# A change to a kernel

A Trainium2 kernel in raw Bass for eight cores. Each change is traced through the code before it is run; then its result is given, and at the end why.

## The inputs

From the reference program:

~~~python
kernel_name = 'mk_seq_postln_d1_jaxref_1024_cbb286'
def setup_inputs(seed: int = 0):
    np.random.seed(seed)
    _w = jnp.asarray
    def _L0_attn_setup():
        import jax, jax.numpy as jnp
        import numpy as np
        D_IN, W_POS = (1024, 128)
        POS2_, POS3_, SCR4_ = (144, 272, 403)
        B, S = (4, 4096)
        def _make_params():
            w_q = np.zeros((W_POS + 1, D_IN), dtype=np.float32)
            b_q = -np.ones(W_POS + 1, dtype=np.float32)
            for k in range(W_POS):
                w_q[k, POS3_ + k] = 2.0
            b_q[W_POS] = 1.0
            w_k = np.zeros((W_POS + 1, D_IN), dtype=np.float32)
            b_k = -np.ones(W_POS + 1, dtype=np.float32)
            for k in range(W_POS):
                w_k[k, POS2_ + k] = 2.0
            b_k[W_POS] = 0.0
            w_v = np.zeros((D_IN, D_IN), dtype=np.float32)
            b_v = np.zeros(D_IN, dtype=np.float32)
            b_v[SCR4_] = 1.0
            k_0 = np.zeros(W_POS + 1, dtype=np.float32)
            k_0[W_POS] = float(W_POS - 1)
            v_0 = np.zeros(D_IN, dtype=np.float32)
            return {k: jnp.asarray(v) for k, v in dict(w_q=w_q, b_q=b_q, w_k=w_k, b_k=b_k, w_v=w_v, b_v=b_v, k_0=k_0, v_0=v_0).items()}
        key = jax.random.key(seed)
        inp = {'x': jax.random.normal(key, (B, S, D_IN), dtype=jnp.float32)}
        inp.update(_make_params())
        return inp
    _L0_attn_in = _L0_attn_setup()
    def _L0_ffn_setup():
        import jax, jax.numpy as jnp
        import numpy as np
        ALPHA = 1.0
        key = jax.random.key(seed)
        ks = jax.random.split(key, 7)
        B, S, IN, OUT = (8, 8192, 1024, 1024)
        RANK, DDIM, UDIM = (4, 100, 50)
        return {'hidden_states': jax.random.normal(ks[0], (B, S, IN), dtype=jnp.float32), 'W': jax.random.normal(ks[1], (OUT, IN), dtype=jnp.float32) * 0.02, 'b': jax.random.normal(ks[2], (OUT,), dtype=jnp.float32) * 0.02, 'lora_down': jax.random.normal(ks[3], (RANK, DDIM), dtype=jnp.float32) * 0.1, 'lora_up': jax.random.normal(ks[4], (UDIM, RANK), dtype=jnp.float32) * 0.1, 'down_aux': jax.random.normal(ks[5], (DDIM, IN), dtype=jnp.float32) * 0.03, 'up_aux': jax.random.normal(ks[6], (OUT, UDIM), dtype=jnp.float32) * 0.03}
    _L0_ffn_in = _L0_ffn_setup()
    _d = {
        "L0_attn_x": _L0_attn_in["x"],
        "L0_attn_w_q": _L0_attn_in["w_q"],
        "L0_attn_b_q": _L0_attn_in["b_q"],
        "L0_attn_w_k": _L0_attn_in["w_k"],
        "L0_attn_b_k": _L0_attn_in["b_k"],
        "L0_attn_w_v": _L0_attn_in["w_v"],
        "L0_attn_b_v": _L0_attn_in["b_v"],
        "L0_attn_k_0": _L0_attn_in["k_0"],
        "L0_attn_v_0": _L0_attn_in["v_0"],
        "L0_ffn_W": _L0_ffn_in["W"],
        "L0_ffn_b": _L0_ffn_in["b"],
        "L0_ffn_lora_down": _L0_ffn_in["lora_down"],
        "L0_ffn_lora_up": _L0_ffn_in["lora_up"],
        "L0_ffn_down_aux": _L0_ffn_in["down_aux"],
        "L0_ffn_up_aux": _L0_ffn_in["up_aux"],
    }
    _x0 = _d["L0_attn_x"]
    _d["L0_attn_x"] = jax.random.normal(jax.random.fold_in(jax.random.key(seed), 1), (8, 2048, 1024), dtype=_x0.dtype)
    del _x0
    return _d
~~~

## The kernel

This version passes the check below. Parts that the changes do not touch are left out, as marked.

~~~python
# ... lines 1 to 5 stand in the diff
F32 = mybir.dt.float32
BF16 = mybir.dt.bfloat16
AX = mybir.AxisListType.X
OP = mybir.AluOpType
AF = mybir.ActivationFunctionType
S = 2048
D = 1024
NT = 16
ND = 8
EPS = 1e-5
WQ = 288
NS = 8
NWARM = 18
NFILL = 4
VU = ([(t, 0) for t in range(8)] + [(t, 1) for t in range(8)]
      + [(t, n) for t in range(8, NT) for n in range(2)])
VBANK = [u % 8 for u in range(16)] + [4 + u % 4 for u in range(8)] + [4 + u % 2 for u in range(8)]
VPREV = [max([p for p in range(u) if VBANK[p] == VBANK[u]], default=-1) for u in range(32)]
def build_nc():
    nc = bass.Bass("TRN2", target_bir_lowering=False)
    x_d = nc.dram_tensor("x", [S, D], F32, kind="ExternalInput")
    xP_d = nc.dram_tensor("xP", [16, 128, 1024], F32, kind="ExternalInput")
    wqkP_d = nc.dram_tensor("wqkP", [2, 128, 4 * WQ], F32, kind="ExternalInput")
# ... lines 29 to 45 stand in the diff
    def region(nbytes):
        off = top[0]
        top[0] += (nbytes + 31) // 32 * 32
        return off
    XT = at("XT", ND * S, BF16, region(ND * S * 2))
    WV = at("WV", ND * D, BF16, region(ND * D * 2))
    WQK = at("WQK", ND * WQ, BF16, region(ND * WQ * 2))
    o_stg = region(49152)
    STG = [at(f"stg{i}", 1024, F32, o_stg + i * 4096) for i in range(12)]
    PT = [at(f"pt{i}", S, BF16, o_stg + i * 4096) for i in range(4)]
    RING = [at(f"ring{i}", D, F32, o_stg + 16384 + i * 4096) for i in range(NS)]
    VH = at("VH", NT * D, BF16, region(NT * D * 2))
    QT = at("QT", S, BF16, region(S * 2))
    KT = at("KT", S, BF16, region(S * 2))
    QR = at("QR", S, BF16, region(S * 2))
    KE = at("KE", 512, BF16, region(1024))
    P = [at(f"p{i}", S, BF16, region(S * 2)) for i in range(2)]
    o_we = region(ND * D * 2)
    WEFF = at("WEFF", ND * D, BF16, o_we)
    WQS = at("WQS", ND * WQ, F32, o_we)
    X1B = [at(f"x1b{i}", D, BF16, region(D * 2)) for i in range(2)]
    o_x1t = region(4 * D * 2)
    X1T = [at(f"x1t{i}", D, BF16, o_x1t + i * D * 2) for i in range(4)]
    DAB = at("DAB", D, BF16, o_x1t)
    UAB = at("UAB", D, BF16, o_x1t + D * 2)
    BVB = at("BVB", D, F32, region(D * 4))
    V0B = at("V0B", D, F32, region(D * 4))
# ... lines 73 to 85 stand in the diff
    NM = at("NM", 16, F32, region(64))
    PS = at("PS", 16, F32, region(64))
# ... lines 88 to 94 stand in the diff
    R1 = at("R1", 16, F32, region(64))
    NM1 = at("NM1", 16, F32, region(64))
    MV2 = at("MV2", 32, F32, region(128))
    MN2 = at("MN2", 16, F32, region(64))
    LN2 = at("LN2", 16, F32, region(64))
    R2 = at("R2", 16, F32, region(64))
    NM2 = at("NM2", 16, F32, region(64))
    assert top[0] <= nc.sbuf_usable_end, top[0]
    PB = nc.alloc_psum_tensor("PB", [128, 4096], F32)
    def bank(b, n=1):
        return PB[:, b * 512:(b + n) * 512]
    sem = nc.alloc_semaphore
# ... lines 107 to 131 stand in the diff
        def _(sy):
            def load_x(k, slot):
                sy.dma_start(STG[slot][:, :], xP_d[k, :, :]).then_inc(q_xp[k], 16)
            def load_wv(k, slot):
                sy.dma_start(STG[slot][:, :], wvP_d[k, :, :]).then_inc(q_wv[k], 16)
            for p in range(4):
                load_x(p, p)
                load_wv(p, 4 + p)
            for p in range(4):
                load_x(4 + p, 8 + p)
            for p in range(4):
                sy.wait_ge(a_xp, p + 1)
                load_wv(4 + p, p)
            for h in range(2):
                sy.dma_start(WQS[:, 4 * h * WQ:4 * (h + 1) * WQ],
                             wqkP_d[h, :, :]).then_inc(q_wqk[h], 16)
            sy.dma_start(BCOL[:, :], bcols_d[:, :]).then_inc(q_bcol, 16)
            for p in range(4):
                sy.wait_ge(v_wv, p + 1)
                load_x(8 + p, 4 + p)
# ... lines 152 to 158 stand in the diff
            def p_transpose(j):
                sy.wait_ge(a_exp, j + 1)
                if j >= 4:
                    sy.wait_ge(t_pv, 2 * (j - 4) + 2)
# ... lines 163 to 182 stand in the diff
                    sy.dma_start(RING[i - 4][:, :],
# ... lines 184 to 196 stand in the diff
        def _(te):
            def warm(n):
                for _ in range(n):
                    te.matmul(bank(7), WZ[:, 0:128], WZ[:, :], start=True, stop=True)
            def qk(sc):
                bq, bk = (2, 3) if sc % 2 == 1 else (0, 1)
                if sc == 0:
                    te.wait_ge(a_wqk, 2)
                    te.wait_ge(v_v, 10)
                elif sc == 1:
                    te.wait_ge(v_v, 12)
                elif sc == 2:
                    te.wait_ge(a_qk, 2)
                else:
                    te.wait_ge(v_xp, 8)
                    te.wait_ge(a_qk, 4)
                for c in range(ND):
                    rhs = XT[:, c * S + sc * 512:c * S + (sc + 1) * 512]
                    iq = te.matmul(bank(bq), WQK[:, c * WQ:c * WQ + 128], rhs,
                                   start=(c == 0), stop=(c == ND - 1))
                    ik = te.matmul(bank(bk), WQK[:, c * WQ + 128:c * WQ + 256], rhs,
                                   start=(c == 0), stop=(c == ND - 1))
                iq.then_inc(t_qk, 1)
                ik.then_inc(t_qk, 1)
            def vmm(u, c):
                t, n = VU[u]
                return te.matmul(bank(VBANK[u]),
                                 XT[:, c * S + t * 128:c * S + (t + 1) * 128],
                                 WV[:, c * D + n * 512:c * D + (n + 1) * 512],
                                 start=(c == 0), stop=(c == ND - 1))
            def vblocks(us, p):
# ... lines 228 to 231 left out
                else:
                    for u in us:
                        vmm(u, 6)
                        vmm(u, 7).then_inc(t_v, 1)
            def vfirst():
                for p in range(4):
                    te.wait_ge(a_xp, p + 1)
                    te.wait_ge(v_wv, p + 1)
# ... lines 240 to 242 left out
                for p in range(4):
                    te.wait_ge(v_xp, p + 1)
                    vblocks(range(4, 8), p)
                for p in range(4):
                    te.wait_ge(a_wv, p + 1)
                    if p == 0:
                        for c in (0, 1):
                            for u in range(8, 12):
                                if c == 0:
                                    te.wait_ge(v_v, u - 7)
                                vmm(u, c)
                        for c in (0, 1):
                            for u in range(12, 16):
                                if c == 0:
                                    te.wait_ge(v_v, u - 7)
                                vmm(u, c)
                    else:
                        vblocks(range(8, 16), p)
            def vunit(u):
                te.wait_ge(v_v, VPREV[u] + 1)
                for c in range(ND):
                    ins = vmm(u, c)
                ins.then_inc(t_v, 1)
            def e2():
                te.wait_ge(a_qk, 6)
                for c in range(ND):
                    for n in range(4):
                        ins = te.matmul(PB[32 * n:32 * n + 32, 0:512],
                                        WQK[:, c * WQ + 256:c * WQ + 288],
                                        XT[:, c * S + n * 512:c * S + (n + 1) * 512],
# ... lines 273 to 315 stand in the diff
                if c == 0:
                    te.wait_ge(a_lora, 1)
                    te.wait_ge(v_v, 24)
# ... lines 319 to 326 stand in the diff
                    te.wait_ge(q_pt[i % 2], 16 * (i // 2 + 1))
                te.wait_ge(v_y, 2 * (i - 1) + n + 1) if i >= 1 else te.wait_ge(v_v, 31 + n)
                for c in range(NT):
                    ins = te.matmul(bank(4 + n), PT[i % 4][:, c * 128:(c + 1) * 128],
                                    VH[:, c * D + n * 512:c * D + (n + 1) * 512],
                                    start=(c == 0), stop=(c == NT - 1))
                ins.then_inc(t_pv, 1)
            def ffn(i, n):
                if n == 0:
                    te.wait_ge(q_x1t[i % 2], 16 * (i // 2 + 1))
                if i == 0:
                    te.wait_ge(v_weff, ND)
                else:
                    te.wait_ge(v_z, 2 * (i - 1) + n + 1)
                for c in range(ND):
                    ins = te.matmul(bank(6 + n), X1T[i % 4][:, c * 128:(c + 1) * 128],
# ... lines 343 to 348 stand in the diff
            qk(0)
            qk(1)
            te.wait_ge(a_xp, 8)
            vunit(16)
            qk(2)
            vunit(17)
            qk(3)
            vunit(18)
# ... lines 357 to 369 stand in the diff
            vunit(26)
            ct(1)
            vunit(27)
            vunit(28)
            scores(1)
            vunit(29)
            ct(2)
            vunit(30)
            ct(3)
            vunit(31)
            for i in range(NT):
                if i + 2 < NT:
                    scores(i + 2)
                pv(i, 0)
                if i < 2:
                    ct(4 + 2 * i)
# ... lines 386 to 397 stand in the diff
            ve.memset(EPSC[:, :], EPS / 4).then_inc(v_init, 1)
            def cast_wv(k):
                h, p = divmod(k, 4)
                ve.wait_ge(q_wv[k], 16)
                ve.tensor_copy(
                    WV[:, :].rearrange("p (c w) -> p c w",
                                       c=ND)[:, 2 * p:2 * p + 2, h * 512:(h + 1) * 512],
                    STG[4 + k][:, :].rearrange("p (c w) -> p c w", c=2)).then_inc(v_wv, 1)
            def cast_x(k, slot):
                sc, p = divmod(k, 4)
                ve.wait_ge(q_xp[k], 16)
                ve.tensor_copy(
                    XT[:, :].rearrange("p (c w) -> p c w",
                                       c=ND)[:, 2 * p:2 * p + 2, sc * 512:(sc + 1) * 512],
                    STG[slot][:, :].rearrange("p (c w) -> p c w", c=2)).then_inc(v_xp, 1)
            def vevac(u):
                t, n = VU[u]
                ve.wait_ge(t_v, u + 1)
                ve.tensor_copy(VH[:, t * D + n * 512:t * D + (n + 1) * 512],
# ... lines 417 to 422 stand in the diff
                                 negate=True).then_inc(v_nm, 1)
            def row_sum(j):
                ve.wait_ge(a_ps, j + 1)
                ve.tensor_scalar(LS[:, j:j + 1], LACC[:, j:j + 1], PS[:, j:j + 1], 2.0,
                                 OP.add, OP.mult)
                ve.drain()
                ve.reciprocal(RLH[:, j:j + 1], LS[:, j:j + 1]).then_inc(v_rl, 1)
            def y_half(i, n):
                sl = slice(n * 512, (n + 1) * 512)
                ve.wait_ge(t_pv, 2 * i + n + 1)
                if n == 0:
                    ve.wait_ge(g_xs, i + 1)
                ve.scalar_tensor_tensor(RING[i % NS][:, sl], bank(4 + n), RLH[:, i:i + 1],
                                        RING[i % NS][:, sl], OP.mult, OP.add).then_inc(v_y, 1)
                ve.drain()
# ... lines 438 to 447 stand in the diff
                    ve.wait_ge(q_w, 128)
                ve.tensor_tensor(WEFF[:, c * D:(c + 1) * D], bank(6, 2),
                                 WEFF[:, c * D:(c + 1) * D], OP.add).then_inc(v_weff, 1)
            def z_half(i, n):
                sl = slice(n * 512, (n + 1) * 512)
                ve.wait_ge(t_ffn, 2 * i + n + 1)
                if n == 0:
                    ve.wait_ge(g_yb, i + 1)
                ve.tensor_tensor(RING[i % NS][:, sl], RING[i % NS][:, sl], bank(6 + n),
                                 OP.add).then_inc(v_z, 1)
                ve.drain()
# ... lines 459 to 468 stand in the diff
                cast_x(4 + p, 8 + p)
                vevac(p)
            for u in range(4, 16):
                vevac(u)
            for p in range(4):
# ... lines 474 to 482 stand in the diff
            vevac(26)
            weff(1)
            row_sum(0)
            vevac(27)
            vevac(28)
            smax(1)
            vevac(29)
            weff(2)
            vevac(30)
            weff(3)
            row_sum(1)
            vevac(31)
            for i in range(NT):
                if i + 2 < NT:
                    smax(i + 2)
                y_half(i, 0)
                if i < 2:
                    weff(4 + 2 * i)
                if i + 2 < NT:
                    row_sum(i + 2)
                y_half(i, 1)
# ... lines 504 to 517 stand in the diff
            def cast_wqk(h):
                ac.wait_ge(q_wqk[h], 16)
                ac.activation(WQK[:, 4 * h * WQ:4 * (h + 1) * WQ],
                              WQS[:, 4 * h * WQ:4 * (h + 1) * WQ], AF.Copy).then_inc(a_wqk, 1)
            def cast_wv(k):
                h, p = divmod(k, 4)
                ac.wait_ge(q_wv[k], 16)
                ac.activation(
                    WV[:, :].rearrange("p (c w) -> p c w",
                                       c=ND)[:, 2 * p:2 * p + 2, h * 512:(h + 1) * 512],
                    STG[p][:, :].rearrange("p (c w) -> p c w", c=2), AF.Copy).then_inc(a_wv, 1)
            def cast_x(k, slot):
                sc, p = divmod(k, 4)
                ac.wait_ge(q_xp[k], 16)
                ac.activation(
                    XT[:, :].rearrange("p (c w) -> p c w",
                                       c=ND)[:, 2 * p:2 * p + 2, sc * 512:(sc + 1) * 512],
                    STG[slot][:, :].rearrange("p (c w) -> p c w", c=2),
                    AF.Copy).then_inc(a_xp, 1)
            def qk_evac(sc):
                bq, bk = (2, 3) if sc % 2 == 1 else (0, 1)
                if sc == 0:
                    ac.wait_ge(q_bcol, 16)
                ac.wait_ge(t_qk, 2 * sc + 2)
                ac.activation(QT[:, sc * 512:(sc + 1) * 512], bank(bq), AF.Identity,
                              bias=BCOL[:, 0:1], scale=1.0).then_inc(a_qk, 1)
                ac.activation(KT[:, sc * 512:(sc + 1) * 512], bank(bk), AF.Identity,
                              bias=BCOL[:, 1:2], scale=1.0).then_inc(a_qk, 1)
            def pexp(j):
                ac.wait_ge(v_nm, j + 1)
                if j >= 2:
                    ac.wait_ge(q_pt[j % 2], 16 * (j // 2))
                ac.activation(P[j % 2][:, :], bank(0, 4), AF.Exp, bias=NM[:, j:j + 1], scale=1.0,
                              accum_out=LACC[:, j:j + 1]).then_inc(a_exp, 1)
                ac.activation(PS[:, j:j + 1], M2[:, 2 * j + 1:2 * j + 2], AF.Exp,
                              bias=NM[:, j:j + 1], scale=1.0).then_inc(a_ps, 1)
            def rstd1(i):
                ac.wait_ge(v_ag1, i + 1)
                ac.activation(LN1[:, i:i + 1], MV1[:, 2 * i + 1:2 * i + 2], AF.Ln,
                              bias=EPSC[:, :], scale=1.0).then_inc(a_ln1, 1)
                ac.wait_ge(a_ln1, i + 1)
# ... lines 559 to 564 stand in the diff
                ac.wait_ge(a_n1, i + 1)
                if i >= 2:
                    ac.wait_ge(q_x1t[i % 2], 16 * (i // 2))
                ac.activation(X1B[i % 2][:, :], RING[i % NS][:, :], AF.Identity,
                              bias=NM1[:, i:i + 1], scale=R1[:, i:i + 1]).then_inc(a_x1b, 1)
            def rstd2(i):
                ac.wait_ge(v_ag2, i + 1)
                ac.activation(LN2[:, i:i + 1], MV2[:, 2 * i + 1:2 * i + 2], AF.Ln,
                              bias=EPSC[:, :], scale=1.0).then_inc(a_ln2, 1)
                ac.wait_ge(a_ln2, i + 1)
# ... lines 575 to 593 stand in the diff
                cast_wv(4 + p)
            for h in range(2):
                cast_wqk(h)
            for p in range(4):
                cast_x(8 + p, 4 + p)
            for sc in range(4):
                qk_evac(sc)
# ... lines 601 to 632 stand in the diff
            g.dma_start(DAB[0:100, :], da_d[:, :]).then_inc(q_lora, 16)
            g.dma_start(UAB[0:50, :], uaT_d[:, :]).then_inc(q_lora, 16)
            g.dma_start(LDB[0:100, :], ldT_d[:, :]).then_inc(q_lora, 16)
            g.dma_start(LUB[0:50, :], lu_d[:, :]).then_inc(q_lora, 16)
            for i in range(NS):
                g.dma_start(RING[i][:, :], x_d[i * 128:(i + 1) * 128, :]).then_inc(q_x[i], 16)
            def add_bv(i):
                g.wait_ge(q_x[i], 16)
                g.tensor_tensor(RING[i % NS][:, :], RING[i % NS][:, :], BVB[:, :],
                                OP.add).then_inc(g_xb, 1)
            def add_sink(i):
                add_bv(i)
                g.wait_ge(v_rl, i + 1)
                if i >= 1:
                    g.wait_ge(g_xs, i)
                g.tensor_scalar(VT[:, :], V0B[:, :], PS[:, i:i + 1], RLH[:, i:i + 1],
                                OP.mult, OP.mult).then_inc(g_vt, 1)
                g.wait_ge(g_vt, i + 1)
                g.wait_ge(g_xb, i + 1)
                g.tensor_tensor(RING[i % NS][:, :], RING[i % NS][:, :], VT[:, :],
                                OP.add).then_inc(g_xs, 1)
            def add_bias(i):
                g.wait_ge(a_x1b, i + 1)
                g.tensor_scalar(RING[i % NS][:, :], RING[i % NS][:, :], R1[:, i:i + 1],
                                NM1[:, i:i + 1], OP.mult, OP.add).then_inc(g_x1, 1)
                g.wait_ge(g_x1, i + 1)
                g.tensor_tensor(RING[i % NS][:, :], RING[i % NS][:, :], BB[:, :],
                                OP.add).then_inc(g_yb, 1)
            g.wait_ge(q_v0b, 16)
            g.wait_ge(q_bvb, 16)
            g.tensor_tensor(V0B[:, :], V0B[:, :], BVB[:, :], OP.subtract).then_inc(g_dv, 1)
            g.wait_ge(g_dv, 1)
            g.tensor_scalar(BVB[:, :], BVB[:, :], 0.5, None, OP.mult).then_inc(g_dv, 1)
            g.wait_ge(g_dv, 2)
            g.wait_ge(q_bb, 16)
            add_sink(0)
            for i in range(NT):
                if i >= 1:
                    add_bias(i - 1)
                if i + 1 < NT:
                    add_sink(i + 1)
            add_bias(NT - 1)
    return nc
_NC_CACHE = {}
def pieces(a, blocks):
    v = a.reshape(blocks, 512, 4, 2, 128).transpose(0, 2, 4, 3, 1)
    return np.ascontiguousarray(v.reshape(blocks * 4, 128, 1024))
def kernel(**inp):
    x = np.ascontiguousarray(np.asarray(inp["L0_attn_x"], dtype=np.float32))
    wq = np.asarray(inp["L0_attn_w_q"], dtype=np.float32)
    bq = np.asarray(inp["L0_attn_b_q"], dtype=np.float32)
    wk = np.asarray(inp["L0_attn_w_k"], dtype=np.float32)
    bk = np.asarray(inp["L0_attn_b_k"], dtype=np.float32)
    wv = np.asarray(inp["L0_attn_w_v"], dtype=np.float32)
    bv = np.asarray(inp["L0_attn_b_v"], dtype=np.float32)
    k0 = np.asarray(inp["L0_attn_k_0"], dtype=np.float32)
    v0 = np.asarray(inp["L0_attn_v_0"], dtype=np.float32)
    W = np.asarray(inp["L0_ffn_W"], dtype=np.float32)
    b = np.asarray(inp["L0_ffn_b"], dtype=np.float32)
    ld = np.asarray(inp["L0_ffn_lora_down"], dtype=np.float32)
    lu = np.asarray(inp["L0_ffn_lora_up"], dtype=np.float32)
    da = np.asarray(inp["L0_ffn_down_aux"], dtype=np.float32)
    ua = np.asarray(inp["L0_ffn_up_aux"], dtype=np.float32)
# ... lines 696 to 729 stand in the diff
    nc = _NC_CACHE["nc"]
    in_maps = []
    for core in range(8):
        m = dict(common)
        m["x"] = np.ascontiguousarray(x[core])
        m["xP"] = pieces(x[core], 4)
        in_maps.append(m)
    res = run_bass_kernel_spmd(nc, in_maps, core_ids=list(range(8)))
    out = np.stack([np.asarray(res.results[core]["out"]) for core in range(8)], axis=0)
    return out.astype(np.float32)
~~~

## The check

Each version is built for the chip and then run in the instruction-level simulator with its race detector on. The run must end, and the outputs must be finite and agree with the reference within bounds. A version can fail by a data race, a semaphore race, a deadlock, NaN or inf, wrong values, a read of memory that it has not written, or a refusal by the build. The simulator fills memory that was never written with NaN and refuses most reads of bytes that still belong to an earlier tile.

## Change 1, to the kernel above

~~~diff
--- before.py
+++ after.py
@@ -1,5 +1,4 @@
 import numpy as np
-import ml_dtypes
 import concourse.bass as bass
 import concourse.mybir as mybir
 from concourse.bass_utils import run_bass_kernel_spmd
@@ -29,17 +28,18 @@
     bcols_d = nc.dram_tensor("bcols", [128, 3], F32, kind="ExternalInput")
     wvP_d = nc.dram_tensor("wvP", [8, 128, 1024], F32, kind="ExternalInput")
     bvb_d = nc.dram_tensor("bvb", [128, D], F32, kind="ExternalInput")
-    k0m_d = nc.dram_tensor("k0m", [128, 1], F32, kind="ExternalInput")
-    k0e_d = nc.dram_tensor("k0e", [2, 1], F32, kind="ExternalInput")
+    k0m_d = nc.dram_tensor("k0m", [128, 32], F32, kind="ExternalInput")
+    k0e_d = nc.dram_tensor("k0e", [128, 32], F32, kind="ExternalInput")
     v0b_d = nc.dram_tensor("v0b", [128, D], F32, kind="ExternalInput")
     bb_d = nc.dram_tensor("bb", [128, D], F32, kind="ExternalInput")
     WT_d = nc.dram_tensor("WT", [D, D], F32, kind="ExternalInput")
     da_d = nc.dram_tensor("da", [100, D], F32, kind="ExternalInput")
     uaT_d = nc.dram_tensor("uaT", [50, D], F32, kind="ExternalInput")
-    ldT_d = nc.dram_tensor("ldT", [100, 4], F32, kind="ExternalInput")
-    lu_d = nc.dram_tensor("lu", [50, 4], F32, kind="ExternalInput")
-    sel_d = nc.dram_tensor("sel", [128, 512], BF16, kind="ExternalInput")
+    ldT_d = nc.dram_tensor("ldT", [100, 32], F32, kind="ExternalInput")
+    lu_d = nc.dram_tensor("lu", [50, 32], F32, kind="ExternalInput")
     out_d = nc.dram_tensor("out", [S, D], F32, kind="ExternalOutput")
+    qrow_d = nc.dram_tensor("qrow", [4, 512], BF16, kind="Internal")
+    sink_d = nc.dram_tensor("sink", [4, 512], F32, kind="Internal")
     top = [16512]
     def at(name, cols, dt, off):
         return nc.alloc_sbuf_tensor_at(name, [128, cols], dt, offset=off)
@@ -73,13 +73,13 @@
     BB = at("BB", D, F32, region(D * 4))
     VT = at("VT", D, F32, region(D * 4))
     AB = at("AB", D, BF16, region(D * 2))
-    UB = at("UB", D, BF16, region(D * 2))
-    LDB = at("LDB", 4, BF16, region(32))
-    LUB = at("LUB", 4, BF16, region(32))
-    SEL = at("SEL", 512, BF16, region(1024))
+    UB = at("UB", 512, BF16, region(1024))
+    LDB = at("LDB", 32, BF16, region(64))
+    LUB = at("LUB", 32, BF16, region(64))
+    SK = at("SK", 512, F32, region(2048))
     WZ = at("WZ", 512, BF16, region(1024))
-    K0M = at("K0M", 1, BF16, region(32))
-    K0E = at("K0E", 1, BF16, region(32))
+    K0M = at("K0M", 32, BF16, region(64))
+    K0E = at("K0E", 32, BF16, region(64))
     BCOL = at("BCOL", 3, F32, region(32))
     EPSC = at("EPSC", 1, F32, region(32))
     M2 = at("M2", 32, F32, region(128))
@@ -88,7 +88,7 @@
     LACC = at("LACC", 16, F32, region(64))
     LS = at("LS", 16, F32, region(64))
     RLH = at("RLH", 16, F32, region(64))
-    ST = at("ST", 24, F32, region(96))
+    ST = at("ST", 36, F32, region(160))
     MV1 = at("MV1", 32, F32, region(128))
     MN1 = at("MN1", 16, F32, region(64))
     LN1 = at("LN1", 16, F32, region(64))
@@ -107,25 +107,26 @@
     q_wqk = [sem(f"q_wqk{i}") for i in range(2)]
     q_xp = [sem(f"q_xp{i}") for i in range(16)]
     q_wv = [sem(f"q_wv{i}") for i in range(8)]
-    q_bcol, q_bvb, q_v0b, q_bb, q_k0, q_sel = (
-        sem(n) for n in ("q_bcol", "q_bvb", "q_v0b", "q_bb", "q_k0", "q_sel"))
+    q_bcol, q_bvb, q_v0b, q_bb, q_k0, q_qrow, q_qr, q_srow, q_sk = (
+        sem(n) for n in ("q_bcol", "q_bvb", "q_v0b", "q_bb", "q_k0", "q_qrow", "q_qr",
+                                "q_srow", "q_sk"))
     q_lora, q_w = sem("q_lora"), sem("q_w")
     q_pt = [sem(f"q_pt{i}") for i in range(2)]
     q_x1t = [sem(f"q_x1t{i}") for i in range(2)]
     q_x = [sem(f"q_x{i}") for i in range(NT)]
     q_out = [sem(f"q_out{i}") for i in range(NS)]
-    t_qk, t_e2, t_qr, t_sink, t_v, t_s = (
-        sem(n) for n in ("t_qk", "t_e2", "t_qr", "t_sink", "t_v", "t_s"))
+    t_qk, t_e2, t_sink, t_v, t_s = (sem(n) for n in ("t_qk", "t_e2", "t_sink", "t_v", "t_s"))
     t_lora, t_ct, t_pv, t_ffn = (sem(n) for n in ("t_lora", "t_ct", "t_pv", "t_ffn"))
-    v_init, v_xp, v_wv, v_v, v_sink, v_nm = (
-        sem(n) for n in ("v_init", "v_xp", "v_wv", "v_v", "v_sink", "v_nm"))
+    v_init, v_xp, v_wv, v_v, v_nm = (
+        sem(n) for n in ("v_init", "v_xp", "v_wv", "v_v", "v_nm"))
     v_rl, v_y, v_ag1, v_weff, v_z, v_ag2 = (
         sem(n) for n in ("v_rl", "v_y", "v_ag1", "v_weff", "v_z", "v_ag2"))
-    a_wqk, a_wv, a_xp, a_qk, a_e2, a_qr, a_exp, a_ps = (
-        sem(n) for n in ("a_wqk", "a_wv", "a_xp", "a_qk", "a_e2", "a_qr", "a_exp", "a_ps"))
+    a_wqk, a_wv, a_xp, a_qk, a_e2, a_sk, a_exp, a_ps = (
+        sem(n) for n in ("a_wqk", "a_wv", "a_xp", "a_qk", "a_e2", "a_sk", "a_exp", "a_ps"))
     a_lora, a_ln1, a_r1, a_n1, a_x1b, a_ln2, a_r2, a_n2, a_out = (
         sem(n) for n in ("a_lora", "a_ln1", "a_r1", "a_n1", "a_x1b", "a_ln2", "a_r2", "a_n2",
                          "a_out"))
+    v_mn1, v_mn2, v_out = (sem(n) for n in ("v_mn1", "v_mn2", "v_out"))
     g_dv, g_xb, g_vt, g_xs, g_x1, g_yb = (sem(n) for n in ("g_dv", "g_xb", "g_vt", "g_xs", "g_x1", "g_yb"))
     with nc.Block() as blk:
         @blk.sync
@@ -152,7 +153,6 @@
             for p in range(4):
                 sy.wait_ge(v_xp, p + 1)
                 load_x(12 + p, 8 + p)
-            sy.dma_start(SEL[:, :], sel_d[:, :]).then_inc(q_sel, 16)
             sy.dma_start(V0B[:, :], v0b_d[:, :]).then_inc(q_v0b, 16)
             sy.dma_start(BVB[:, :], bvb_d[:, :]).then_inc(q_bvb, 16)
             sy.dma_start(BB[:, :], bb_d[:, :]).then_inc(q_bb, 16)
@@ -163,20 +163,19 @@
                 sy.dma_start_transpose(PT[j % 4][:, :].rearrange("p (c q) -> p c q", c=NT),
                                        P[j % 2][:, :]).then_inc(q_pt[j % 2], 16)
             def store(k):
-                if k < NT - 1:
-                    sy.wait_ge(a_out, k + 1)
-                    sy.dma_start(out_d[k * 128:(k + 1) * 128, :],
-                                 RING[k % NS][:, :]).then_inc(q_out[k % NS], 16)
-                else:
-                    for n in range(2):
-                        sy.wait_ge(a_out, k + 1 + n)
-                        sy.dma_start(out_d[k * 128:(k + 1) * 128, n * 512:(n + 1) * 512],
-                                     RING[k % NS][:, n * 512:(n + 1) * 512]
-                                     ).then_inc(q_out[k % NS], 16)
+                sy.wait_ge(a_out, k + 1)
+                sy.dma_start(out_d[k * 128:(k + 1) * 128, :],
+                             RING[k % NS][:, :]).then_inc(q_out[k % NS], 16)
+            def x1_transpose(i):
+                sy.wait_ge(a_x1b, i + 1)
+                if i >= 4:
+                    sy.wait_ge(t_ffn, 2 * (i - 4) + 2)
+                sy.dma_start_transpose(X1T[i % 4][:, :].rearrange("p (c q) -> p c q", c=ND),
+                                       X1B[i % 2][:, :]).then_inc(q_x1t[i % 2], 16)
             p_transpose(0)
             p_transpose(1)
             for i in range(NT):
-                if i >= 3:
+                if 3 <= i < NT - 1:
                     store(i - 3)
                 if 4 <= i < 12:
                     sy.wait_ge(q_out[i - 4], 16)
@@ -184,13 +183,12 @@
                                  x_d[(i + 4) * 128:(i + 5) * 128, :]).then_inc(q_x[i + 4], 16)
                 if i + 2 < NT:
                     p_transpose(i + 2)
-                sy.wait_ge(a_x1b, i + 1)
-                if i >= 4:
-                    sy.wait_ge(t_ffn, 2 * (i - 4) + 2)
-                sy.dma_start_transpose(X1T[i % 4][:, :].rearrange("p (c q) -> p c q", c=ND),
-                                       X1B[i % 2][:, :]).then_inc(q_x1t[i % 2], 16)
-            for k in range(NT - 3, NT):
+                x1_transpose(i)
+            for k in range(NT - 4, NT - 1):
                 store(k)
+            sy.wait_ge(a_out, NT)
+            sy.dma_start(out_d[(NT - 1) * 128:NT * 128, 0:512],
+                         RING[NS - 1][:, 0:512]).then_inc(q_out[NS - 1], 16)
             for r in range(NS):
                 sy.wait_ge(q_out[r], 48 if r == NS - 1 else 32)
         @blk.tensor
@@ -273,43 +271,44 @@
                                         start=(c == 0), stop=(c == ND - 1),
                                         tile_position=(0, 32 * n))
                 ins.then_inc(t_e2, 1)
-            def spread_q():
+            def sinks():
                 te.wait_ge(a_e2, 1)
-                te.wait_ge(q_sel, 16)
+                te.wait_ge(a_qk, 8)
+                te.wait_ge(q_k0, 32)
                 for n in range(4):
-                    ins = te.matmul(bank(n), SEL[:, n * 128:(n + 1) * 128], KE[:, :],
-                                    start=True, stop=True)
-                ins.then_inc(t_qr, 1)
-            def sinks():
-                te.wait_ge(a_lora, 1)
-                te.wait_ge(q_k0, 32)
-                for j in range(NT):
-                    te.matmul(PB[:, j:j + 1], QT[:, j * 128:(j + 1) * 128],
-                              K0M[:, :], start=True, stop=False)
-                    ins = te.matmul(PB[:, j:j + 1], QR[0:2, j * 128:(j + 1) * 128],
-                                    K0E[0:2, :], start=False, stop=True)
+                    te.matmul(PB[32 * n:32 * n + 32, 512:1024], K0M[:, :],
+                              QT[:, n * 512:(n + 1) * 512], start=True, stop=False,
+                              tile_position=(0, 32 * n))
+                for n in range(4):
+                    ins = te.matmul(PB[32 * n:32 * n + 32, 512:1024], K0E[32 * n:32 * n + 2, :],
+                                    KE[32 * n:32 * n + 2, :], start=False, stop=True,
+                                    tile_position=(32 * n, 32 * n))
                 ins.then_inc(t_sink, 1)
             def lora():
-                te.wait_ge(a_qr, 1)
+                te.wait_ge(a_sk, 1)
                 te.wait_ge(q_lora, 64)
+                for h in range(2):
+                    for n in range(2):
+                        te.matmul(PB[32 * n:32 * n + 32, h * 512:(h + 1) * 512], LDB[0:100, :],
+                                  DAB[0:100, h * 512:(h + 1) * 512], start=True, stop=True,
+                                  tile_position=(0, 32 * n))
                 for n in range(2):
-                    te.matmul(PB[0:4, n * 512:(n + 1) * 512], LDB[0:100, :],
-                              DAB[0:100, n * 512:(n + 1) * 512], start=True, stop=True)
-                for n in range(2):
-                    ins = te.matmul(PB[0:4, (2 + n) * 512:(3 + n) * 512], LUB[0:50, :],
-                                    UAB[0:50, n * 512:(n + 1) * 512], start=True, stop=True)
+                    ins = te.matmul(PB[32 * n:32 * n + 32, 1024:1536], LUB[0:50, :],
+                                    UAB[0:50, n * 512:(n + 1) * 512], start=True, stop=True,
+                                    tile_position=(0, 32 * n))
                 ins.then_inc(t_lora, 1)
             def scores(j):
                 if j == 0:
-                    te.wait_ge(v_sink, 1)
+                    te.wait_ge(a_lora, 1)
+                    te.wait_ge(q_qr, 16)
                 else:
                     te.wait_ge(a_exp, j)
                 for n in range(4):
                     te.matmul(bank(n), QT[:, j * 128:(j + 1) * 128],
                               KT[:, n * 512:(n + 1) * 512], start=True, stop=False)
                 for n in range(4):
-                    ins = te.matmul(bank(n), QR[32 * n:32 * n + 2, j * 128:(j + 1) * 128],
-                                    KE[32 * n:32 * n + 2, :], start=False, stop=True,
+                    ins = te.matmul(bank(n), QR[32 * n:32 * n + 1, j * 128:(j + 1) * 128],
+                                    KE[32 * n:32 * n + 1, :], start=False, stop=True,
                                     tile_position=(32 * n, 0))
                 ins.then_inc(t_s, 1)
             def ct(c):
@@ -319,8 +318,9 @@
                 else:
                     te.wait_ge(v_weff, c)
                 for n in range(2):
-                    ins = te.matmul(bank(6 + n), AB[0:4, c * 128:(c + 1) * 128],
-                                    UB[0:4, n * 512:(n + 1) * 512], start=True, stop=True)
+                    ins = te.matmul(bank(6 + n), AB[32 * n:32 * n + 4, c * 128:(c + 1) * 128],
+                                    UB[32 * n:32 * n + 4, :], start=True, stop=True,
+                                    tile_position=(32 * n, 0))
                 ins.then_inc(t_ct, 1)
             def pv(i, n):
                 if n == 0:
@@ -343,6 +343,17 @@
                                     WEFF[:, c * D + n * 512:c * D + (n + 1) * 512],
                                     start=(c == 0), stop=(c == ND - 1))
                 ins.then_inc(t_ffn, 1)
+            def ffn_end():
+                i = NT - 1
+                te.wait_ge(v_y, 2 * i + 1)
+                for q, dst in ((2, bank(7)[:, 0:256]), (3, bank(4)[:, 0:256])):
+                    if q == 2:
+                        te.wait_ge(v_z, 2 * (i - 1) + 2)
+                    for c in range(ND):
+                        ins = te.matmul(dst, X1T[i % 4][:, c * 128:(c + 1) * 128],
+                                        WEFF[:, c * D + q * 256:c * D + (q + 1) * 256],
+                                        start=(c == 0), stop=(c == ND - 1))
+                    ins.then_inc(t_ffn, 1)
             te.wait_ge(v_init, 1)
             warm(NWARM)
             vfirst()
@@ -357,13 +368,12 @@
             e2()
             vunit(19)
             vunit(20)
-            spread_q()
+            sinks()
             vunit(21)
             vunit(22)
             lora()
             vunit(23)
             vunit(24)
-            sinks()
             vunit(25)
             ct(0)
             scores(0)
@@ -386,12 +396,14 @@
                 pv(i, 1)
                 if i < 2:
                     ct(5 + 2 * i)
-                else:
+                elif i < NT - 2:
                     ffn(i - 2, 0)
                     ffn(i - 2, 1)
-            for i in range(NT - 2, NT):
+            for i in range(NT - 4, NT - 1):
                 ffn(i, 0)
                 ffn(i, 1)
+            ffn(NT - 1, 0)
+            ffn_end()
         @blk.vector
         def _(ve):
             ve.memset(WZ[:, :], 0.0).then_inc(v_init, 1)
@@ -417,6 +429,8 @@
                                bank(VBANK[u])).then_inc(v_v, 1)
             def smax(j):
                 ve.wait_ge(t_s, j + 1)
+                if j == 0:
+                    ve.wait_ge(q_sk, 16)
                 ve.reduce_max(M2[:, 2 * j:2 * j + 1], bank(0, 4), axis=AX)
                 ve.drain()
                 ve.tensor_reduce(NM[:, j:j + 1], M2[:, 2 * j:2 * j + 2], axis=AX, op=OP.max,
@@ -438,10 +452,11 @@
                 ve.bn_stats(ST[:, 6 * n:6 * n + 6], RING[i % NS][:, sl])
             def aggr1(i):
                 ve.drain()
-                ve.bn_aggr(MV1[:, 2 * i:2 * i + 2], ST[:, 0:12])
+                ve.bn_aggr(MV1[:, 2 * i:2 * i + 2],
+                           ST[:, 0:12]).then_inc(v_ag1, 1)
                 ve.drain()
                 ve.tensor_scalar_mul(MN1[:, i:i + 1], MV1[:, 2 * i:2 * i + 1],
-                                     -1.0).then_inc(v_ag1, 1)
+                                     -1.0).then_inc(v_mn1, 1)
             def weff(c):
                 ve.wait_ge(t_ct, c + 1)
                 if c == 0:
@@ -459,10 +474,31 @@
                 ve.bn_stats(ST[:, 12 + 6 * n:18 + 6 * n], RING[i % NS][:, sl])
             def aggr2(i):
                 ve.drain()
-                ve.bn_aggr(MV2[:, 2 * i:2 * i + 2], ST[:, 12:24])
+                ve.bn_aggr(MV2[:, 2 * i:2 * i + 2],
+                           ST[:, 12:24]).then_inc(v_ag2, 1)
                 ve.drain()
                 ve.tensor_scalar_mul(MN2[:, i:i + 1], MV2[:, 2 * i:2 * i + 1],
-                                     -1.0).then_inc(v_ag2, 1)
+                                     -1.0).then_inc(v_mn2, 1)
+            def z_end():
+                i = NT - 1
+                ve.wait_ge(g_yb, i + 1)
+                for q in range(4):
+                    sl = slice(q * 256, (q + 1) * 256)
+                    src = (bank(6)[:, 0:256], bank(6)[:, 256:512], bank(7)[:, 0:256],
+                           bank(4)[:, 0:256])[q]
+                    ve.wait_ge(t_ffn, 2 * i + max(q, 1))
+                    ve.tensor_tensor(RING[i % NS][:, sl], RING[i % NS][:, sl], src, OP.add)
+                    ve.drain()
+                    ve.bn_stats(ST[:, 12 + 6 * q:18 + 6 * q], RING[i % NS][:, sl])
+                ve.drain()
+                ve.bn_aggr(MV2[:, 2 * i:2 * i + 2], ST[:, 12:36]).then_inc(v_ag2, 1)
+                ve.drain()
+                ve.tensor_scalar_mul(MN2[:, i:i + 1], MV2[:, 2 * i:2 * i + 1],
+                                     -1.0).then_inc(v_mn2, 1)
+                ve.wait_ge(a_r2, i + 1)
+                ve.tensor_scalar(RING[i % NS][:, 512:1024], RING[i % NS][:, 512:1024],
+                                 MV2[:, 2 * i:2 * i + 1], R2[:, i:i + 1],
+                                 OP.subtract, OP.mult).then_inc(v_out, 1)
             for p in range(4):
                 cast_wv(p)
             for p in range(4):
@@ -474,9 +510,6 @@
                 cast_x(12 + p, 8 + p)
             for u in range(16, 25):
                 vevac(u)
-            ve.wait_ge(t_sink, 1)
-            ve.tensor_copy(M2[:, :].rearrange("p (j k) -> p j k", k=2)[:, :, 1],
-                           PB[:, 0:NT]).then_inc(v_sink, 1)
             vevac(25)
             weff(0)
             smax(0)
@@ -504,14 +537,15 @@
                 aggr1(i)
                 if i < 2:
                     weff(5 + 2 * i)
-                else:
+                elif i < NT - 2:
                     z_half(i - 2, 0)
                     z_half(i - 2, 1)
                     aggr2(i - 2)
-            for i in range(NT - 2, NT):
+            for i in range(NT - 4, NT - 1):
                 z_half(i, 0)
                 z_half(i, 1)
                 aggr2(i)
+            z_end()
         @blk.scalar
         def _(ac):
             ac.preload_act_table_set("natural_log_exp_and_others")
@@ -559,6 +593,7 @@
                 ac.activation(R1[:, i:i + 1], LN1[:, i:i + 1], AF.Exp,
                               scale=-0.5).then_inc(a_r1, 1)
                 ac.wait_ge(a_r1, i + 1)
+                ac.wait_ge(v_mn1, i + 1)
                 ac.activation(NM1[:, i:i + 1], MN1[:, i:i + 1], AF.Copy,
                               scale=R1[:, i:i + 1]).then_inc(a_n1, 1)
             def x1b(i):
@@ -575,19 +610,14 @@
                 ac.activation(R2[:, i:i + 1], LN2[:, i:i + 1], AF.Exp,
                               scale=-0.5).then_inc(a_r2, 1)
                 ac.wait_ge(a_r2, i + 1)
+                ac.wait_ge(v_mn2, i + 1)
                 ac.activation(NM2[:, i:i + 1], MN2[:, i:i + 1], AF.Copy,
                               scale=R2[:, i:i + 1]).then_inc(a_n2, 1)
             def norm2(i):
                 ac.wait_ge(a_n2, i + 1)
-                if i < NT - 1:
-                    ac.activation(RING[i % NS][:, :], RING[i % NS][:, :], AF.Identity,
-                                  bias=NM2[:, i:i + 1], scale=R2[:, i:i + 1]).then_inc(a_out, 1)
-                else:
-                    for n in range(2):
-                        sl = slice(n * 512, (n + 1) * 512)
-                        ac.activation(RING[i % NS][:, sl], RING[i % NS][:, sl], AF.Identity,
-                                      bias=NM2[:, i:i + 1],
-                                      scale=R2[:, i:i + 1]).then_inc(a_out, 1)
+                w = D if i < NT - 1 else 512
+                ac.activation(RING[i % NS][:, 0:w], RING[i % NS][:, 0:w], AF.Identity,
+                              bias=NM2[:, i:i + 1], scale=R2[:, i:i + 1]).then_inc(a_out, 1)
             for p in range(4):
                 cast_x(p, p)
             for p in range(4):
@@ -601,32 +631,35 @@
             ac.wait_ge(t_e2, 1)
             ac.activation(KE[:, :], bank(0), AF.Identity,
                           bias=BCOL[:, 2:3], scale=1.0).then_inc(a_e2, 1)
-            ac.wait_ge(t_qr, 1)
-            ac.activation(QR[:, :], bank(0, 4), AF.Copy).then_inc(a_qr, 1)
+            ac.wait_ge(t_sink, 1)
+            ac.activation(SK[:, :], bank(1), AF.Copy).then_inc(a_sk, 1)
             ac.wait_ge(t_lora, 1)
-            ac.activation(AB[0:4, :], PB[0:4, 0:1024], AF.Copy)
-            ac.activation(UB[0:4, :], PB[0:4, 1024:2048], AF.Copy).then_inc(a_lora, 1)
+            ac.activation(AB[0:64, :], PB[0:64, 0:1024], AF.Copy)
+            ac.activation(UB[0:64, :], PB[0:64, 1024:1536], AF.Copy).then_inc(a_lora, 1)
             pexp(0)
             pexp(1)
             ac.wait_ge(v_init, 2)
             for i in range(NT):
-                if i >= 3:
+                if 3 <= i < NT - 1:
                     rstd2(i - 3)
                     norm2(i - 3)
                 if i + 2 < NT:
                     pexp(i + 2)
                 rstd1(i)
                 x1b(i)
-            for i in range(NT - 3, NT):
+            for i in range(NT - 4, NT):
                 rstd2(i)
                 norm2(i)
+            ac.wait_ge(v_out, 1)
+            ac.dma_start(out_d[(NT - 1) * 128:NT * 128, 512:1024],
+                         RING[NS - 1][:, 512:1024]).then_inc(q_out[NS - 1], 16)
         @blk.gpsimd
         def _(g):
-            g.dma_start(K0M[:, :], k0m_d[:, :]).then_inc(q_k0, 16)
-            g.dma_start(K0E[0:2, :], k0e_d[:, :]).then_inc(q_k0, 16)
             g.wait_ge(a_wqk, 2)
             g.wait_ge(v_xp, 8)
             g.wait_ge(a_xp, 8)
+            g.dma_start(K0M[:, :], k0m_d[:, :]).then_inc(q_k0, 16)
+            g.dma_start(K0E[:, :], k0e_d[:, :]).then_inc(q_k0, 16)
             for c in range(ND):
                 g.dma_start(WEFF[:, c * D:(c + 1) * D],
                             WT_d[c * 128:(c + 1) * 128, :]).then_inc(q_w, 16)
@@ -696,34 +729,36 @@
     wqkT = np.zeros((D, WQ), dtype=np.float32)
     wqkT[:, 0:128] = wq[:128].T
     wqkT[:, 128:256] = wk[:128].T
-    wqkT[:, 256] = wq[128]
-    wqkT[:, 257] = wk[128]
+    wqkT[:, 256] = wk[128]
+    wqkT[:, 257] = wq[128]
     bcols = np.zeros((128, 3), dtype=np.float32)
     bcols[:, 0] = bq[:128]
     bcols[:, 1] = bk[:128]
-    bcols[0::32, 2] = bq[128]
-    bcols[1::32, 2] = bk[128]
-    sel = np.zeros((128, 512), dtype=ml_dtypes.bfloat16)
-    for n in range(4):
-        sel[32 * n, n * 128 + 1:(n + 1) * 128:32] = 1.0
-    k0e = np.zeros((2, 1), dtype=np.float32)
-    k0e[1, 0] = k0[128]
+    bcols[0::32, 2] = bk[128]
+    bcols[1::32, 2] = bq[128]
+    k0m = np.zeros((128, 32), dtype=np.float32)
+    k0m[:, 0] = k0[:128]
+    k0e = np.zeros((128, 32), dtype=np.float32)
+    k0e[1::32, 0] = k0[128]
+    ldT = np.zeros((100, 32), dtype=np.float32)
+    ldT[:, 0:4] = ld.T
+    luT = np.zeros((50, 32), dtype=np.float32)
+    luT[:, 0:4] = lu
     common = dict(
         wqkP=np.ascontiguousarray(
             wqkT.reshape(2, 4, 128, WQ).transpose(0, 2, 1, 3).reshape(2, 128, 4 * WQ)),
         bcols=bcols,
         wvP=pieces(wv, 2),
         bvb=np.ascontiguousarray(np.tile(bv[None, :], (128, 1))),
-        k0m=np.ascontiguousarray(k0[:128, None]),
+        k0m=k0m,
         k0e=k0e,
         v0b=np.ascontiguousarray(np.tile(v0[None, :], (128, 1))),
         bb=np.ascontiguousarray(np.tile(b[None, :], (128, 1))),
         WT=np.ascontiguousarray(W.T),
         da=np.ascontiguousarray(da),
         uaT=np.ascontiguousarray(ua.T),
-        ldT=np.ascontiguousarray(ld.T),
-        lu=np.ascontiguousarray(lu),
-        sel=sel,
+        ldT=ldT,
+        lu=luT,
     )
     if "nc" not in _NC_CACHE:
         _NC_CACHE["nc"] = build_nc()
~~~

### Trace

1. The diff, hunk by hunk.
- Import of `ml_dtypes` dropped.
- DRAM: `k0m`, `k0e`, `ldT`, `lu` widened to 32 columns; `sel_d` gone; Internal `qrow_d` [4,512] BF16 and `sink_d` [4,512] F32 added.
- SBUF: `UB` 512 columns, `LDB`, `LUB`, `K0M`, `K0E` 32 columns, `SEL` replaced by `SK` 512 F32, `ST` 36 columns.
- Semaphores: `q_sel`, `t_qr`, `v_sink`, `a_qr` gone; `q_qrow`, `q_qr`, `q_srow`, `q_sk`, `a_sk`, `v_mn1`, `v_mn2`, `v_out` added.
- Sync: `SEL` load removed; `store` simplified; `x1_transpose` factored out; last store is half a row.
- Tensor: `spread_q` removed; `sinks` on bank 1; `lora` on banks 0 to 2; `scores` reads one row of `QR`/`KE`; `ct` row-tiled; `ffn_end` added; the last calls shifted.
- Vector: `smax(0)` waits on `q_sk`; early increments in `aggr1`/`aggr2`; `z_end`; the `M2` copy removed.
- Scalar: `NM1`/`NM2` waits; `norm2` width; `QR` copy replaced by `SK` copy; `AB`/`UB` on 64 partitions; a final DMA.
- GpSimd: `K0M`/`K0E` loads moved below three waits.
- Host: the e2 rows swapped, padded arrays.

2. Space: `UB` falls from 2048 to 1024 bytes, `SEL` (1024) gives way to `SK` (2048), four small regions grow by 32 each and `ST` by 64. Net growth is 192 bytes. The total cannot be formed from a printed limit, and the growth is small.

3. `sinks()`: waits `a_e2` 1, `a_qk` 8, `q_k0` 32. It writes `PB[32 * n:32 * n + 32, 512:1024]`, bank 1. Who used bank 1 before? `qk(2)` writes it as `bk`, drained by `qk_evac(2)`; `a_qk` 8 covers all four evacuations. V units from 16 on use banks 4 to 7. The second pass has row tiles 32n and column tiles 32n in one bank. The Trainium skill's PSUM page reports the row-tile collision for one bank and quadrant; here n=0..3 land in four quadrants. Within each quadrant the pair is start then accumulate. `K0E[32n:32n+2]` matches `KE[32n:32n+2]`: row 0 is k with weight 0, row 1 is q with weight `k0[128]`, as the swapped host rows give. All 128 partitions of `K0E` are loaded. This closes.

4. Moved `K0M` loads: GpSimd first waits `a_wqk` 2, `v_xp` 8, `a_xp` 8. Do those depend on `sinks()`? `v_xp` 8 comes from `cast_x(12 + p, 8 + p)` after `vevac(15)`, fed by `vfirst`; `a_xp` 8 follows `cast_x(8 + p, 4 + p)`. Neither waits on anything later on the tensor queue. The DMA casts F32 to BF16 from GpSimd, which the DMA page permits. No cycle.

5. `SK` and `lora`: ACT waits `t_sink` 1, copies `bank(1)` to `SK`, increments `a_sk`. `lora` waits `a_sk` 1 before writing banks 0 and 1; the bank 0 reader (`KE` copy) increments `a_e2`, awaited earlier by `sinks`. `lora` fills partitions 0 to 63 of banks 0, 1 and 2, exactly what `AB[0:64]` and `UB[0:64]` read after `t_lora`. For `ct(0)`, n=1 uses `AB[32:36]` and `UB[32:36]`, where `UB` holds columns 512 to 1023. Written, padded with zeros, and gated by `a_lora`. Closed.

6. `scores(0)`: the old `te.wait_ge(v_sink, 1)` became `te.wait_ge(a_lora, 1)` and `te.wait_ge(q_qr, 16)`. Who increments `q_qr`? Formerly `QR` came from `ac.activation(QR[:, :], bank(0, 4), AF.Copy)`, which the diff deletes. The intent suggested by `qrow_d` is a DMA of `KE` rows to DRAM and back into `QR`. Go through each queue for it.
- Sync: loads of `xP`, `wvP`, `wqkP`, `BCOL`, then `V0B`, `BVB`, `BB`, then `p_transpose`, `store`, ring loads, `x1_transpose`. No `q_qr`.
- ACT: after `a_e2` comes `ac.wait_ge(t_sink, 1)`, then `SK`, `AB`, `UB`, `pexp(0)`. Its only added DMA is the final `out_d` store.
- GpSimd: `K0M`, `K0E`, eight `WEFF`, four lora loads, `RING`, then the adds.

7. Could a left-out line do it? The hunks cover the marked diff ranges. The two left-out ranges sit in `vblocks` and `vfirst` on the tensor queue and belong to the old text, where the names `q_qr` and `q_sk` did not exist. An unchanged line there cannot increment a semaphore that only this diff creates. So `q_qr` stays at 0.

8. The same question for `q_sk`: `smax(0)` has `ve.wait_ge(q_sk, 16)`, standing in for the removed vector copy into column `2 * j + 1` of `M2`. `SK` is written by ACT, but no line moves it to `sink_d` or into `M2`. `q_qrow` and `q_srow` likewise have neither increment nor wait. Both DMA hops are absent; only their endpoints remain.

9. Follow the stall. The tensor queue runs `vunit(24)`, `vunit(25)`, `ct(0)`, then `scores(0)`, and blocks on `q_qr` >= 16 with value 0. `t_s` stays 0, so DVE, past `weff(0)`, blocks in `smax(0)` at `t_s` 1; even past that it would block on `q_sk`. ACT blocks in `pexp(0)` on `v_nm` 1. Sync blocks in `p_transpose(0)` on `a_exp` 1. GpSimd blocks in `add_sink(0)` on `v_rl` 1. All five queues wait for ever, on every schedule.

10. Does anything fail earlier? `QR` and the odd columns of `M2` are never written, but their reads lie behind the stalled waits (`QR` in `scores(0)`, `M2` in the reduction after `smax(0)`'s waits), so no unwritten read is reached. `T`-side work up to that point was covered in steps 3 to 5.

11. The tail, briefly. `z_end` reads `bank(4)[:, 0:256]`, and `ffn_end` waits `v_y` 2*15+1 = 31 before writing it, which is the half-0 reader of bank 4. `t_ffn` reaches 31, 32, 33 for `max(q, 1)` = 1, 2, 3. `q_out[7]` receives 16 for tile 7 and two 16s for tile 15, matching 48. The `ST` range 12:36 holds four groups of six. These are consistent but unreached.

12. Weighing: steps 3 to 5 leave no conflict ahead of the stall, and the missing increments of `q_qr` and `q_sk` are certain on every schedule. The forecast is a hang at `scores(0)`, with the unwritten `QR` and `M2` masked behind it.

Verdict before the run: it deadlocks (chance of passing: 2 in 100).

### Result

The version deadlocked.

~~~text
DeadlockException: Deadlock detected!
simulate(): machine quiescent with 5 timeline(s) still parked — deadlock:
  Core 0: PE is stuck at I-710 (EventSemaphore, just before kernel.py:307): q_qr (Sem132) is 0 and must be >= 16. Nothing found on this core adds to it.
  Core 0: SP is stuck at I-163 (EventSemaphore, just before kernel.py:163): a_exp (Sem191) is 0 and must be >= 1. ACT I-2518 (Activation, kernel.py:584) would add 1, but comes 1 instruction after I-2517, where ACT is stuck; 15 more instructions would add to it.
  Core 0: PL is stuck at I-2920 (EventSemaphore, just before kernel.py:681): v_rl (Sem179) is 0 and must be >= 1. DVE I-1897 (Reciprocal, kernel.py:443) would add 1, but comes 12 instructions after I-1885, where DVE is stuck; 15 more instructions would add to it.
  Core 0: DVE is stuck at I-1885 (EventSemaphore, just before kernel.py:434): t_s (Sem169) is 0 and must be >= 1. PE I-718 (Matmult, kernel.py:310) would add 1, but comes 8 instructions after I-710, where PE is stuck; 15 more instructions would add to it.
  Core 0: ACT is stuck at I-2517 (EventSemaphore, just before kernel.py:584): v_nm (Sem178) is 0 and must be >= 1. DVE I-1889 (TensorReduce, kernel.py:436) would add 1, but comes 4 instructions after I-1885, where DVE is stuck; 15 more instructions would add to it.
~~~

## Trying a fix

Steps 6 and 8 found it: PE's message shows `q_qr` 0, needing 16, with no adder. `q_sk` lacks one too. Both DRAM hops must be supplied. Sync, after its bias loads, suits: every producer is independent of its later work. Split copies need waits of 64 and 256.

~~~diff
--- before.py
+++ after.py
@@ -157,4 +157,23 @@
             sy.dma_start(BVB[:, :], bvb_d[:, :]).then_inc(q_bvb, 16)
             sy.dma_start(BB[:, :], bb_d[:, :]).then_inc(q_bb, 16)
+            sy.wait_ge(a_e2, 1)
+            for n in range(4):
+                sy.dma_start(qrow_d[n:n + 1, :],
+                             KE[32 * n + 1:32 * n + 2, :]).then_inc(q_qrow, 16)
+            sy.wait_ge(q_qrow, 64)
+            for n in range(4):
+                sy.dma_start(QR[32 * n:32 * n + 1, :].rearrange("p (c w) -> p c w", c=4),
+                             qrow_d[:, :].rearrange("(o c) w -> o c w", o=1)
+                             ).then_inc(q_qr, 16)
+            sy.wait_ge(a_sk, 1)
+            for n in range(4):
+                sy.dma_start(sink_d[n:n + 1, :],
+                             SK[32 * n:32 * n + 1, :]).then_inc(q_srow, 16)
+            sy.wait_ge(q_srow, 64)
+            for j in range(NT):
+                n, a = divmod(j, 4)
+                sy.dma_start(M2[:, 2 * j + 1:2 * j + 2],
+                             sink_d[n, a * 128:(a + 1) * 128].rearrange("(p k) -> p k", k=1)
+                             ).then_inc(q_sk, 16)
             def p_transpose(j):
                 sy.wait_ge(a_exp, j + 1)
@@ -301,5 +320,5 @@
                 if j == 0:
                     te.wait_ge(a_lora, 1)
-                    te.wait_ge(q_qr, 16)
+                    te.wait_ge(q_qr, 64)
                 else:
                     te.wait_ge(a_exp, j)
@@ -431,5 +450,5 @@
                 ve.wait_ge(t_s, j + 1)
                 if j == 0:
-                    ve.wait_ge(q_sk, 16)
+                    ve.wait_ge(q_sk, 256)
                 ve.reduce_max(M2[:, 2 * j:2 * j + 1], bank(0, 4), axis=AX)
                 ve.drain()
~~~

`a_e2` and `a_sk` depend on no later Sync instruction, so the copies are issued and the counts reach 64 and 256 before `scores(0)` and `smax(0)` need them. Each DRAM read waits for all its writes. `QR` rows 32n get the full query row; odd `M2` columns get token j * 128 + p. No space is added. The remaining risks are the build's view of the one-element rows and a fault in the previously unreached tail. Chance of passing: 82 in 100.

The patched version passed the check.

The pass confirms that the 28 copies supply `QR`, the odd `M2` columns and both counts, and that the tail completes; the patched version was not run on a chip. The patch cures the fault. It raises the waits of 16 on `q_qr` and `q_sk` to 64 and 256, because four and sixteen copies add to them and their readers need all of those copies. The counts need not arrive before the two queues reach these waits: `scores(0)` and `smax(0)` are held until they do. No run tested either pair of hops alone.

## Why change 1 failed

A wait for at least a count above the semaphore's present value passes only if increments bring the semaphore up to that count; declaring a semaphore adds nothing. The rule comes from the code and the message. Before the change `t_qr` and `a_qr` ordered the `QR` copy, and `v_sink` the copy into `M2`, each with its own increment. A chip would hang too; the Trainium skill's page on debugging hangs lists unsatisfiable semaphore waits among the causes.

The trace in hindsight. The forecast was right, and by the right cause. Steps 6 and 7 decided it: a search of the queues for an increment of `q_qr`, then the argument that unchanged left-out lines cannot increment a semaphore created by this diff. The message confirms that argument. Step 9's five parked waits match the message one for one.

Step 8's second fault, `q_sk`, is real in the code though the failing run never reached it; the patched version supplies its increments.

Recounted and holding: the net 192 bytes, `v_y` 31, `t_ffn` 31 to 33, and 48 on `q_out[7]`.

The conclusions of steps 3 to 5 and 11 gain support from the pass, in the simulator only.

To carry over. When a change replaces a producer and gives its consumer a new semaphore, search every queue for the line that increments it and for the line that writes the consumer's buffer. Declared semaphores and DRAM tensors with no use are a sign that a transfer is missing.
